# A change to a kernel

A Trainium2 kernel in raw Bass. Each change is traced through the code before it is run; then its result is given, and at the end why.

## The inputs

The reference program's inputs, by name, type and shape:

~~~text
x: float32 [12500, 256]
src: int32 [200000]
dst: int32 [200000]
edge_weight: float32 [200000]
L0_gnn_W: float32 [256, 256]
L0_gnn_b: float32 [256]
L0_gnn_W1: float32 [256, 256]
L0_gnn_b1: float32 [256]
L0_gnn_W2: float32 [256, 256]
L0_gnn_b2: float32 [256]
L0_mix_w_qkv: float32 [256, 768]
L0_mix_b_qkv: float32 [768]
L0_mix_kln_g: float32 [32]
L0_mix_kln_b: float32 [32]
L0_mix_vln_g: float32 [32]
L0_mix_vln_b: float32 [32]
L0_mix_w1: float32 [256, 256]
L0_mix_b1: float32 [256]
L0_mix_w2: float32 [256, 256]
L0_mix_b2: float32 [256]
L0_ffn_gamma: float32 [256]
L0_ffn_beta: float32 [256]
L0_ffn_Wr: float32 [256, 8]
L0_ffn_br: float32 [8]
L0_ffn_W1: float32 [8, 256, 512]
L0_ffn_b1: float32 [8, 512]
L0_ffn_W2: float32 [8, 512, 256]
L0_ffn_b2: float32 [8, 256]
~~~

## The kernel

This version passes the check below. Parts that the changes do not touch are left out, as marked.

~~~python
from contextlib import ExitStack
import concourse.bass as bass
from concourse import mybir
P = 128
N_NODES, D, N_EDGES = 12500, 256, 200000
HEADS, HEADC = 8, 32
N_EXPERTS, HIDDEN = 8, 512
EPS = 1e-5
DC = D // P
HC = HIDDEN // P
BLOCKS = -(-N_NODES // P)
assert BLOCKS % 2 == 0
NODES = BLOCKS * P
PAIRS = BLOCKS // 2
COLS = 16
EDGE_COLS = BLOCKS * COLS
assert EDGE_COLS * P >= N_EDGES
STEP_TILES = 16
STEPS = 104
TILES = STEPS * STEP_TILES
assert TILES >= N_EDGES // P + BLOCKS
SLOTS = COLS + 1
DST_BITS = 14
assert NODES <= 1 << DST_BITS
RING = 4
assert STEPS <= P and STEPS % 2 == 0 and STEPS >= BLOCKS and STEP_TILES % (2 * RING) == 0
HEADS_PER_CHUNK = P // HEADC
# ... lines 28 to 40 stand in the diff
AX = mybir.AxisListType
def start_after(eng, sem, count):
    if not isinstance(count, int) or count > 0:
        eng.wait_ge(sem, count)
class Shared:
    pass
def gps_layer(nc, A, out):
    with ExitStack() as whole:
# ... lines 49 to 51 left out
        def sem(name):
            k.sems.append(nc.alloc_semaphore(name=name))
            return k.sems[-1]
# ... lines 55 to 58 left out
        k.sem, k.phase_done = sem, phase_done
        k.sb = lambda name, shape, dt=F32, ctx=whole: ctx.enter_context(nc.sbuf_tensor(name, shape, dt))
# ... lines 61 to 67 left out
        k.y_rows = nc.dram_tensor("y_rows", [P * X_TILES, D], F32).ap()
        k.iota_row = k.sb("iota_row", [P, P])
        k.ident = k.sb("ident", [P, P])
        k.ones = k.sb("ones", [P, P])
        k.eps = k.sb("eps", [P, 1])
        k.arena = k.sb("arena", [P, 7 * DC * D])
# ... lines 74 to 100 left out
    sb = lambda name, shape, dt=F32: k.sb(name, shape, dt, ctx)
# ... lines 102 to 112 left out
    s.keep = sb("keep", [P, BLOCKS, SLOTS])
    s.onehot = sb("onehot", [P, 2, BLOCKS, SLOTS])
    s.count = sb("count", [P, 2, BLOCKS, SLOTS])
# ... lines 116 to 119 left out
def setup(k, s):
    nc, A = k.nc, k.A
    with ExitStack() as ctx:
        sb = lambda name, shape, dt=F32: k.sb(name, shape, dt, ctx)
# ... lines 124 to 133 left out
        tri = sb("tri", [P, P])
# ... lines 135 to 139 left out
        total_i = sb("total_i", [P, BLOCKS], I32)
        tiles_i = sb("tiles_i", [P, BLOCKS], I32)
        tiles_f = sb("tiles_f", [P, BLOCKS])
        tile_end = sb("tile_end", [P, BLOCKS])
        tile_start = sb("tile_start", [P, BLOCKS])
# ... lines 145 to 159 left out
        prefix_done, wT_ready, wT_copied = k.sem("prefix_done"), k.sem("wT_ready"), k.sem("wT_copied")
# ... lines 161 to 163 left out
        rows = lambda w: w.rearrange("(c p) n -> p c n", p=P)
# ... lines 165 to 348 left out
    ctx = ExitStack()
    with ctx:
        sb = lambda name, shape, dt=F32: k.sb(name, shape, dt, ctx)
# ... lines 352 to 360 left out
        pos = sb("pos", [P, COLS], I32)
        lane = sb("lane", [P, COLS], I32)
# ... lines 363 to 570 left out
def degrees_and_weights(k):
    nc, A = k.nc, k.A
    BUFS = 4
    with ExitStack() as ctx:
        sb = lambda name, shape, dt=F32: k.sb(name, shape, dt, ctx)
# ... lines 576 to 591 left out
        got = [k.sem(f"got{b}") for b in range(BUFS)]
# ... lines 593 to 600 left out
        with nc.Block() as block:
# ... lines 602 to 613 left out
            def _(act):
# ... lines 615 to 617 left out
                for c in range(CHUNKS):
                    act.wait_ge(got[c % BUFS], 16 * (c // BUFS + 1))
                    for t in range(CHUNK):
                        n = c * CHUNK + t
                        act.activation(k.acc[:, n, :], rows_in[:, c % BUFS, t, :], ACT.Copy,
                                       scale=k.dinv[:, n:n + 1]).then_inc(scaled, 1)
            @block.gpsimd
            def _(pool):
                pool.memset(headmask[:, :], 0.0).then_inc(mask_made, 1)
                pool.wait_ge(mask_made, 1)
                for h in range(HEADS_PER_CHUNK):
                    cut = slice(h * HEADC, (h + 1) * HEADC)
                    pool.memset(headmask[cut, cut], 1.0 / N_NODES).then_inc(mask_made, 1)
            @block.vector
            def _(dve):
# ... lines 633 to 639 left out
                dve.tensor_tensor(k.dinv[:, :], inverse[:, :], positive[:, :], ALU.mult).then_inc(dinv_done, 1)
# ... lines 641 to 644 left out
                dve.tensor_scalar(t1[:, :, :], k.vk[:, :, :], hg, None, ALU.mult).then_inc(kv_step, 1)
                dve.tensor_scalar(col[:, :], k.vsum[:, :], hg, None, ALU.mult).then_inc(kv_step, 1)
                dve.tensor_scalar(t3[:, 0, 0:1], hb, float(N_NODES), None, ALU.mult).then_inc(kv_step, 1)
                dve.wait_ge(kv_step, 3)
                dve.scalar_tensor_tensor(out=t2[:, :, :], in0=k.ksum[:, :, :], scalar=hb, in1=t1[:, :, :],
                                         op0=ALU.mult, op1=ALU.add).then_inc(kv_step, 1)
                dve.tensor_scalar(k.vsum[:, :], col[:, :], t3[:, 0, 0:1], None, ALU.add).then_inc(kv_step, 1)
                dve.wait_ge(kv_step, 5)
                for c in range(DC):
                    dve.tensor_tensor(by_head(t1, c), by_head(t2, c), g, ALU.mult).then_inc(kv_step, 1)
                dve.wait_ge(kv_step, 5 + DC)
                for c in range(DC):
                    dve.scalar_tensor_tensor(out=by_head(t3, c), in0=b, scalar=k.vsum[:, c:c + 1], in1=by_head(t1, c),
                                             op0=ALU.mult, op1=ALU.add).then_inc(kv_step, 1)
                dve.wait_ge(kv_step, 5 + 2 * DC)
                dve.wait_ge(mask_made, 1 + HEADS_PER_CHUNK)
                for c in range(DC):
                    dve.tensor_tensor(kvT[:, c, :], t3[:, c, :], headmask[:, :], ALU.mult).then_inc(kvT_done, 1)
# ... lines 663 to 684 left out
def node_phases(k, ctx):
    k.acc = k.sb("acc", [P, BLOCKS, D], F32, ctx)
    degrees_and_weights(k)
    k.phase_done()
# ... lines 689 to 695 stand in the diff
        k.expert_parts = lambda up, down: (
            up[:, 0:DC * HIDDEN].rearrange("p (c n) -> p c n", c=DC), up[:, DC * HIDDEN:UP],
            down[:, 0:HC * D].rearrange("p (c n) -> p c n", c=HC), down[:, HC * D:DOWN])
        k.expert_words = k.sb("expert_words", [P, X_TRIPS], I32, inner)
        k.gb = k.sb("gb", [P, 2, DC], F32, inner)
        k.weights_in = k.nc.alloc_semaphore(name="weights_in")
        k.ids = k.sb("ids", [P, X_TILES + X_UNROLL], I32, inner)
        with ExitStack() as routing:
            k.logits = k.sb("logits", [P, BLOCKS, N_EXPERTS], F32, routing)
# ... lines 705 to 713 left out
def gather_and_mix(k):
    nc, A = k.nc, k.A
    with ExitStack() as ctx:
        sb = lambda name, shape, dt=F32: k.sb(name, shape, dt, ctx)
        recs = sb("recs", [P, TILES + STEP_TILES, 2], I32)
        idx = sb("idx", [P, 2, STEP_TILES], I32)
# ... lines 720 to 722 left out
        rows = sb("rows", [P, STEP_TILES, D])
# ... lines 724 to 733 left out
        recs_in, cleared = k.sem("recs_in"), k.sem("cleared")
        got = [k.sem(f"row_in{t}") for t in range(STEP_TILES)]
        in_x = [k.sem(f"x2_in{h}") for h in range(2)]
        in_xn = [k.sem(f"xn2_in{h}") for h in range(2)]
        part_out = [k.sem(f"part_out{h}") for h in range(2)]
        (idx_done, loci_done, loc_done, ewt_done, pick_done, seg_done, added, xT2_done, xT2_copied, h_done,
         gelu_done, o_done, skip_done, skip2_done, part_done, gather_held) = (
            k.sem(name) for name in ("idx_done loci_done loc_done ewt_done pick_done seg_done added xT2_done xT2_copied h_done "
# ... lines 742 to 747 left out
        with nc.Block() as block:
            @block.sync
            def _(sp):
# ... lines 751 to 754 left out
                with sp.Fori(0, PAIRS) as i:
                    for h in range(2):
# ... lines 757 to 759 left out
                        sp.dma_start(x[:, h:h + 1, :], by_block(A["x"])[:, bass.ds(n + AHEAD, 1), :]).then_inc(in_x[h], 16)
                        sp.dma_start(xn[:, h:h + 1, :],
                                     by_block(k.xn_dram)[:, bass.ds(n + AHEAD, 1), :]).then_inc(in_xn[h], 16)
# ... lines 763 to 770 left out
            def _(pool):
                with pool.Fori(0, STEPS // 2) as i:
                    for h in range(2):
                        pool.wait_ge(idx_done, 2 * i + h + 1)
                        for t in range(STEP_TILES):
                            pool.wait_ge(seg_done, (2 * i + h) * STEP_TILES + t + 1)
                            pool.sem_inc(gather_held, 1)
                            pool.indirect_dma_start(
                                out=rows[:, t, :], out_offset=None, in_=k.table,
                                in_offset=bass.IndirectOffsetOnAxis(idx[:, h, t:t + 1], 0),
                                bounds_check=NODES - 1, oob_is_err=False).then_inc(got[t], 16)
            @block.scalar
            def _(act):
                with act.Fori(0, PAIRS) as i:
                    for h in range(2):
# ... lines 786 to 792 left out
                        for f in range(DC):
                            act.activation(hT[:, f, :], ps_h[:, f * P:(f + 1) * P], ACT.Gelu,
                                           bias=k.mix_c[:, f:f + 1]).then_inc(gelu_done, 1)
# ... lines 796 to 891 left out
def head(k):
# ... lines 893 to 895 left out
    with ExitStack() as ctx:
        sb = lambda name, shape, dt=F32: k.sb(name, shape, dt, ctx)
# ... lines 898 to 920 left out
        def trips(eng, body):
            for i in range(PEELED):
                body(i, [s for s in range(STAGES) if i >= s])
            with eng.Fori(PEELED, PAIRS) as i:
                body(i, range(STAGES))
            for i in range(PAIRS, PAIRS + STAGES - 1):
                body(i, [s for s in range(STAGES) if i - s < PAIRS])
        with nc.Block() as block:
# ... lines 929 to 931 left out
                def body(i, stages):
                    if 2 in stages:
                        j = i - 2
                        sp.wait_ge(xl_done, 2 * j + 2)
                        sp.dma_start(by_block(k.ffn_rows)[:, bass.ds(2 * j, 2), :], xl[:, :, :]).then_inc(rows_out, 16)
                    if 1 in stages:
                        j = i - 1
                        sp.wait_ge(x1_done, j + 1)
                        sp.dma_start(part[:, :, :], by_block(k.part_dram)[:, bass.ds(2 * j + 2, 2), :]).then_inc(in_part, 16)
# ... lines 941 to 944 left out
            def _(act):
# ... lines 946 to 959 left out
                def body(i, stages):
                    if 0 in stages:
                        start_after(act, h7T_done, i)
                        for h in both:
                            act.activation(h7[:, h:h + 1, :], k.acc[:, bass.ds(2 * i + h, 1), :], ACT.Copy,
                                           scale=k.dinv[:, bass.ds(2 * i + h, 1)]).then_inc(h7_done, 1)
                    if 1 in stages:
                        j = i - 1
                        act.wait_ge(hid_done, j + 1)
                        start_after(act, gout_done, j)
                        for f in range(DC):
                            act.activation(rT[:, f, :], halves(ps_h)[:, f, :], ACT.Relu,
                                           bias=k.gcn_c[:, f:f + 1]).then_inc(relu_done, 1)
                    if 2 in stages:
                        j = i - 2
                        act.wait_ge(mv_done, 2 * j + 2)
                        start_after(act, rstd_done, j)
                        act.activation(std[:, :], mv[:, :, 1], ACT.Sqrt, bias=eps2[:, :], scale=1.0 + EPS).then_inc(std_done, 1)
                    if 3 in stages:
                        j = i - 3
                        act.wait_ge(f_done, j + 1)
                        start_after(act, lg_done, j)
                        for c in range(DC):
                            act.activation(fT[:, c, :], halves(ps_f)[:, c, :], ACT.Identity, scale=k.gb[:, 0, c:c + 1],
                                           bias=k.gb[:, 1, c:c + 1]).then_inc(fT_copied, 1)
                    if 0 in stages:
                        act.wait_ge(h7T_done, i + 1)
                        start_after(act, hid_done, i)
                        act.activation(hT[:, :, :], halves(ps_T), ACT.Copy).then_inc(h7T_copied, 1)
                trips(act, body)
            @block.vector
            def _(dve):
                dve.memset(eps2[:, :], EPS * EPS).then_inc(eps2_made, 1)
                dve.wait_ge(consts_in, 64)
                def body(i, stages):
                    if 2 in stages:
                        j = i - 2
                        dve.wait_ge(x1_done, j + 1)
                        dve.sem_inc(held, 1)
                        for h in both:
                            dve.bn_stats(stats[:, h, :], k.acc[:, bass.ds(2 * j + h, 1), :][:, 0, :]).then_inc(stats_done, 1)
                        dve.wait_ge(stats_done, 2 * j + 2)
                        dve.sem_inc(held, 1)
                        for h in both:
                            dve.bn_aggr(mv[:, h, :], stats[:, h, :]).then_inc(mv_done, 1)
                        dve.wait_ge(std_done, j + 1)
                        dve.reciprocal(rstd[:, :], std[:, :]).then_inc(rstd_done, 1)
                        start_after(dve, rows_out, 16 * j)
                        start_after(dve, f_done, j)
                        dve.wait_ge(rstd_done, j + 1)
                        for h in both:
                            dve.tensor_scalar(xl[:, h:h + 1, :], k.acc[:, bass.ds(2 * j + h, 1), :], mv[:, h, 0:1],
                                              rstd[:, h:h + 1], ALU.subtract, ALU.mult).then_inc(xl_done, 1)
                    if 3 in stages:
                        j = i - 3
                        dve.wait_ge(lg_done, j + 1)
                        dve.tensor_tensor(k.logits[:, bass.ds(2 * j, 2), :],
                                          ps_l[:, 0:2 * N_EXPERTS].rearrange("p (h e) -> p h e", h=2),
                                          br[:, :].unsqueeze(1).to_broadcast([P, 2, N_EXPERTS]), ALU.add).then_inc(lgb_done, 1)
                    if 1 in stages:
                        j = i - 1
                        dve.wait_ge(gout_done, j + 1)
                        dve.wait_ge(in_part, 16 * (j + 1))
                        dve.tensor_tensor(k.acc[:, bass.ds(2 * j, 2), :], halves(ps_o), part[:, :, :], ALU.add).then_inc(x1_done, 1)
                trips(dve, body)
            @block.tensor
            def _(pe):
                pe.wait_ge(consts_in, 64)
                def turn(bank, rows):
# ... lines 1029 to 1032 left out
                def body(i, stages):
# ... lines 1034 to 1042 left out
                    if 3 in stages:
# ... lines 1044 to 1046 left out
                        turn(ps_f, xl).then_inc(f_done, 1)
                    if 0 in stages:
                        pe.wait_ge(h7_done, 2 * i + 2)
                        start_after(pe, h7T_copied, i)
                        turn(ps_T, h7).then_inc(h7T_done, 1)
# ... lines 1052 to 1060 left out
                    if 3 in stages:
# ... lines 1062 to 1064 left out
                        for h in both:
                            for c in range(DC):
                                last = pe.matmul(ps_l[:, h * N_EXPERTS:(h + 1) * N_EXPERTS], fT[:, c, h * P:(h + 1) * P],
                                                 wr[:, c, :], start=(c == 0), stop=(c == DC - 1))
                        last.then_inc(lg_done, 1)
                trips(pe, body)
def route(k):
    nc = k.nc
    with ExitStack() as ctx:
        sb = lambda name, shape, dt=F32: k.sb(name, shape, dt, ctx)
        rev = sb("rev", [P, N_EXPERTS])
# ... lines 1076 to 1098 stand in the diff
        tile_e = sb("tile_e", [P, X_TILES + X_UNROLL])
        word = sb("word4", [P, X_TRIPS])
        row_id = sb("row_id", [P, BLOCKS], I32)
# ... lines 1102 to 1120 stand in the diff
        with nc.Block() as block:
            @block.scalar
# ... lines 1123 to 1128 stand in the diff
                pool.memset(keep[:, :, 1:], 1.0).then_inc(made, 1)
                pool.memset(keep[:, :, 0:1], 0.0).then_inc(made, 1)
                pool.iota(tile_no_i[:, :], pattern=[[1, X_TILES + X_UNROLL]], base=0, channel_multiplier=0).then_inc(made, 1)
                pool.iota(row_id[:, :], pattern=[[P, BLOCKS]], base=0, channel_multiplier=1).then_inc(made, 1)
                pool.wait_ge(tri_made, 1)
                pool.affine_select(out=tri[:, :], in_=tri[:, :], compare_op=ALU.is_gt, fill=0.0,
                                   base=0, pattern=[[1, P]], channel_multiplier=-1).then_inc(made, 1)
            @block.vector
            def _(dve):
                steps = [0]
                def after_last(op):
                    op.then_inc(step, 1)
                    steps[0] += 1
                    dve.wait_ge(step, steps[0])
                after_last(dve.tensor_scalar(rev[:, :], k.iota_row[:, 0:N_EXPERTS], -1.0, float(N_EXPERTS), ALU.mult, ALU.add))
                rev_all = rev[:, :].unsqueeze(1).to_broadcast(shape)
                for j in range(TOP):
                    after_last(dve.tensor_reduce(best[:, j, :], logits, AX.X, ALU.max))
# ... lines 1147 to 1156 stand in the diff
                                       ALU.add).then_inc(counted, 1)
                dve.wait_ge(e2_done, 1)
                after_last(dve.tensor_scalar(den[:, :], e2[:, :], 1.0, None, ALU.add))
# ... lines 1160 to 1176 stand in the diff
                dve.tensor_copy(ident_no, row_id[:, :]).then_inc(routed, 1)
                dve.tensor_copy(tile_no, tile_no_i[:, :]).then_inc(routed, 1)
# ... lines 1179 to 1225 stand in the diff
    with ExitStack() as ctx:
        sb = lambda name, shape, dt=F32: k.sb(name, shape, dt, ctx)
        spans = iter(range(0, k.arena.shape[1], D))
        def room(slots, columns):
            taken = [next(spans) for _ in range(slots * columns // D)]
            return k.arena[:, taken[0]:taken[0] + slots * columns].rearrange("p (s n) -> p s n", s=slots)
        xrow = room(X_UNROLL, D)
# ... lines 1233 to 1242 stand in the diff
        (idx_done, x_done, xT_copied, up_copied, down_copied, hid_done, gelu_done, down_done, y_done,
         held) = (
            k.sem("tile_" + name) for name in (
                "idx_done x_done xT_copied up_copied down_copied hid_done gelu_done down_done y_done "
# ... lines 1247 to 1262 stand in the diff
                def body(t, u, i):
                    sp.wait_ge(y_done, t + 1)
                    sp.dma_start(k.y_rows[bass.ds(t * P, P), :], y[:, u % 2, :]).then_inc(y_out[u % 2], 16)
                trips(sp, body)
                for j in range(2):
                    sp.wait_ge(y_out[j], 16 * X_TILES // 2)
            @block.gpsimd
            def _(pool):
                def body(t, u, i):
                    pool.wait_ge(idx_done, t + 1)
                    pool.sem_inc(held, 1)
# ... lines 1274 to 1280 stand in the diff
                    act.wait_ge(x_done, t + 1)
                    start_after(act, hid_done, t - 1)
                    for c in range(DC):
                        act.activation(xT[:, slot, c * P:(c + 1) * P], ps_x[slot][:, c * P:(c + 1) * P], ACT.Identity,
                                       scale=k.gb[:, 0, c:c + 1], bias=k.gb[:, 1, c:c + 1]).then_inc(xT_copied, 1)
                transposed(0, 0)
                def body(t, u, i):
                    slot = u % 2
                    if not (isinstance(t, int) and t + 1 == X_TILES):
                        transposed(t + 1, 1 - slot)
                    act.wait_ge(hid_done, t + 1)
                    start_after(act, down_done, t - 1)
                    for c in range(HC):
                        act.activation(hT[:, slot, c * P:(c + 1) * P], ps_h[slot][:, c * P:(c + 1) * P], ACT.Gelu,
                                       bias=parts[slot][1][:, c:c + 1]).then_inc(gelu_done, 1)
                trips(act, body)
            @block.vector
            def _(dve):
                for u in range(X_UNROLL):
                    dve.tensor_copy(idx[:, u:u + 1], ids[:, u:u + 1]).then_inc(idx_done, 1)
                dve.wait_ge(k.weights_in, 16 * N_WEIGHTS)
                def finish(t, slot, uses):
# ... lines 1303 to 1315 stand in the diff
                    start_after(dve, gelu_done, HC * t)
                    dve.tensor_copy(up_now[:, 1 - slot:2 - slot, :], k.up_all[:, bass.ds(e[1], 1), :]).then_inc(up_copied, 1)
                    dve.wait_ge(x_done, t + 1)
# ... lines 1319 to 1325 stand in the diff
                def turn(t, u, i):
                    pe.wait_ge(got[u], 16 * (i + 1))
                    start_after(pe, xT_copied, DC * (t - 1))
                    for c in range(DC):
                        last = pe.transpose(ps_x[u % 2][:, c * P:(c + 1) * P], xrow[:, u, c * P:(c + 1) * P], k.ident[:, :])
                    last.then_inc(x_done, 1)
                def down(t, slot):
# ... lines 1333 to 1335 left out
                    for c in range(HC):
                        last = pe.matmul(ps_y[slot][:, 0:D], hT[:, slot, c * P:(c + 1) * P], parts[slot][2][:, c, :],
                                         start=(c == 0), stop=(c == HC - 1))
                    last.then_inc(down_done, 1)
                turn(0, 0, 0)
                def body(t, u, i):
                    slot = u % 2
                    if not (isinstance(t, int) and t + 1 == X_TILES):
                        turn(t + 1, (u + 1) % X_UNROLL, i + (u + 1) // X_UNROLL)
                    pe.wait_ge(xT_copied, DC * t + DC)
                    pe.wait_ge(up_copied, t + 1)
                    start_after(pe, gelu_done, HC * (t - 1))
                    for c in range(HC):
                        for d in range(DC):
                            last = pe.matmul(ps_h[slot][:, c * P:(c + 1) * P], parts[slot][0][:, d, c * P:(c + 1) * P],
                                             xT[:, slot, d * P:(d + 1) * P], start=(d == 0), stop=(d == DC - 1))
                    last.then_inc(hid_done, 1)
                    if not (isinstance(t, int) and t == 0):
                        down(t - 1, 1 - slot)
                trips(pe, body)
                down(X_TILES - 1, (X_TILES - 1) % 2)
def combine(k):
    nc = k.nc
    with ExitStack() as ctx:
        sb = lambda name, shape, dt=F32: k.sb(name, shape, dt, ctx)
        idx = sb("idx6", [P, 2, TOP, CHUNK], I32)
        rows = sb("rows6", [P, 2, TOP, CHUNK, D])
        got = [k.sem(f"y_in{h}") for h in range(2)]
# ... lines 1364 to 1412 stand in the diff
    "kln_b": "L0_mix_kln_b", "vln_g": "L0_mix_vln_g", "vln_b": "L0_mix_vln_b", "mix_w1": "L0_mix_w1",
    "mix_b1": "L0_mix_b1", "mix_w2": "L0_mix_w2", "mix_b2": "L0_mix_b2", "gamma": "L0_ffn_gamma",
    "beta": "L0_ffn_beta", "Wr": "L0_ffn_Wr", "br": "L0_ffn_br", "W1": "L0_ffn_W1", "b1": "L0_ffn_b1",
    "W2": "L0_ffn_W2", "b2": "L0_ffn_b2",
# ... lines 1417 to 1440 left out
~~~

## The check

Each version is built for the chip and then run in the instruction-level simulator with its race detector on. The run must end, and the outputs must be finite and agree with the reference within bounds. A version can fail by a data race, a semaphore race, a deadlock, NaN or inf, wrong values, a read of memory that it has not written, or a refusal by the build. The simulator fills memory that was never written with NaN and refuses most reads of bytes that still belong to an earlier tile.

## Change 1, to the kernel above

~~~diff
--- before.py
+++ after.py
@@ -28,13 +28,19 @@
 AHEAD = 2
 TOP = 2
 X_UNROLL = 4
-X_TILES = -(-(BLOCKS * TOP + N_EXPERTS - 1) // X_UNROLL) * X_UNROLL
+HALVES = 2
+HALF = BLOCKS // HALVES
+GROUPS = HALVES * N_EXPERTS
+HALF_TILES = HALF * TOP + N_EXPERTS - 1
+X_TILES = -(-(BLOCKS * TOP + GROUPS - 1) // X_UNROLL) * X_UNROLL
 X_TRIPS = X_TILES // X_UNROLL
 UP = DC * HIDDEN + HC
 DOWN = HC * D + D
 CHUNK = 7
 CHUNKS = BLOCKS // CHUNK
 assert CHUNKS * CHUNK == BLOCKS and CHUNKS % 2 == 0
+HALF_CHUNKS = HALF // CHUNK
+assert HALF_CHUNKS * CHUNK == HALF and HALF_CHUNKS % 2 == 1
 F32, I32, BF16 = mybir.dt.float32, mybir.dt.int32, mybir.dt.bfloat16
 ALU = mybir.AluOpType
 ACT = mybir.ActivationFunctionType
@@ -689,7 +695,7 @@
     gather_and_mix(k)
     k.phase_done()
     k.gate_w = k.sb("gate_w", [P, TOP, BLOCKS], F32, ctx)
-    k.pos = k.sb("pos4", [P, TOP, BLOCKS], I32, ctx)
+    k.pos = k.sb("pos4", [P, HALVES, TOP, HALF], I32, ctx)
     with ExitStack() as inner:
         k.up_all = k.sb("up_all", [P, N_EXPERTS, UP], F32, inner)
         k.down_all = k.sb("down_all", [P, N_EXPERTS, DOWN], F32, inner)
@@ -1076,23 +1082,25 @@
         best = sb("best", [P, TOP, BLOCKS])
         first = sb("first", [P, BLOCKS])
         score = sb("score", [P, BLOCKS, N_EXPERTS])
-        hit = sb("hit", [P, N_EXPERTS, TOP, BLOCKS])
+        hit = sb("hit", [P, GROUPS, TOP, HALF])
         gap = sb("gap", [P, BLOCKS])
         e2, den = gap, first
         tri = sb("tri4", [P, P])
         flat = lambda t: t.rearrange("p e i -> p (e i)")
         hit_flat = hit[:, :, :, :].rearrange("p e j b -> p (e j b)")
-        SLOT = 2 * TOP
-        size = N_EXPERTS * TOP * BLOCKS
-        keep, count = (k.arena[:, n * size:(n + 1) * size].rearrange("p (e i) -> p e i", e=N_EXPERTS) for n in range(2))
+        SLOT = HALVES * TOP
+        LANES_BY_ACT = [f * TOP for f in range(HALVES)]
+        LANES_BY_DVE = [slot for slot in range(SLOT) if slot not in LANES_BY_ACT]
+        size = GROUPS * TOP * HALF
+        keep, count = (k.arena[:, n * size:(n + 1) * size].rearrange("p (e i) -> p e i", e=GROUPS) for n in range(2))
         rest = k.arena[:, 2 * size:]
         place, tile_no = rest[:, 0:TOP * BLOCKS], rest[:, TOP * BLOCKS:TOP * BLOCKS + X_TILES + X_UNROLL]
-        total_i = sb("total4_i", [P, N_EXPERTS], I32)
-        tiles_i = sb("tiles4_i", [P, N_EXPERTS], I32)
-        tiles = sb("tiles4", [P, N_EXPERTS])
-        tile_end = sb("tile4_end", [P, N_EXPERTS])
-        tile_start = sb("tile4_start", [P, N_EXPERTS])
-        base = sb("base4", [P, N_EXPERTS])
+        total_i = sb("total4_i", [P, GROUPS], I32)
+        tiles_i = sb("tiles4_i", [P, GROUPS], I32)
+        tiles = sb("tiles4", [P, GROUPS])
+        tile_end = sb("tile4_end", [P, GROUPS])
+        tile_start = sb("tile4_start", [P, GROUPS])
+        base = sb("base4", [P, GROUPS])
         lane_i = place.bitcast(I32)
         tile_i = sb("tile4", [P, TOP * BLOCKS], I32)
         tile_no_i = sb("tile_no_i", [P, X_TILES + X_UNROLL], I32)
@@ -1102,19 +1110,23 @@
         spare = flat(keep)
         lane, tile, ident_no = (spare[:, n * 256:n * 256 + w] for n, w in enumerate((TOP * BLOCKS, TOP * BLOCKS, BLOCKS)))
         zeros = spare[:, 768:768 + X_TILES]
+        minus_lane = spare[:, 1024:1024 + TOP * BLOCKS]
+        distance = spare[:, 1280:1280 + HALVES * P].rearrange("p (m n) -> p m n", m=HALVES)
         at_lane = hit_flat[:, 0:SLOT * P].rearrange("p (s n) -> p s n", s=SLOT)
         at_tile = hit_flat[:, SLOT * P:SLOT * (P + X_TILES)].rearrange("p (s n) -> p s n", s=SLOT)
         ps_n = k.ps("ps4_n", [P, 512], ctx)
         ps_id = k.ps("ps4_id", [P, 512], ctx)
         (step, gap_done, e2_done, tri_made, made, counted, prefix_done, routed, lane_made, tile_made, placed,
-         all_placed, zeros_made) = (
+         all_placed, zeros_made, lanes_ready, distance_made, act_made) = (
             k.sem("route_" + name) for name in (
                 "step gap_done e2_done tri_made made counted prefix_done routed lane_made tile_made placed "
-                "all_placed zeros_made").split())
+                "all_placed zeros_made lanes_ready distance_made act_made").split())
         shape = [P, BLOCKS, N_EXPERTS]
         per_row = lambda t: t.unsqueeze(2).to_broadcast(shape)
-        by_row = lambda j: hit[:, :, j, :].rearrange("p e b -> p b e")
-        by_expert = lambda t: t[:, :].unsqueeze(2).to_broadcast([P, N_EXPERTS, TOP * BLOCKS])
+        of_half = lambda t, f: t[:, f * HALF:(f + 1) * HALF, :]
+        by_row = lambda f, j: hit[:, f * N_EXPERTS:(f + 1) * N_EXPERTS, j, :].rearrange("p e b -> p b e")
+        by_group = lambda t: t[:, :].unsqueeze(2).to_broadcast([P, GROUPS, TOP * HALF])
+        SPANS = ((0, HALF_TILES), (HALF * TOP, X_TILES))
         hits = hit[:, :, :, :].rearrange("p e j b -> p e (j b)")
         logits = k.logits[:, :, :]
         LOWEST = -3.0e38
@@ -1123,6 +1135,16 @@
             def _(act):
                 act.wait_ge(gap_done, 1)
                 act.activation(e2[:, :], gap[:, :], ACT.Exp).then_inc(e2_done, 1)
+                act.wait_ge(lanes_ready, 1)
+                with act.Fori(0, HALF) as i:
+                    for m, slot in enumerate(LANES_BY_ACT):
+                        f, j = divmod(slot, TOP)
+                        act.activation(distance[:, m, :], k.iota_row[:, :], ACT.Abs,
+                                       bias=minus_lane[:, bass.ds(f * TOP * HALF + j * HALF + i, 1)]).then_inc(distance_made, 1)
+                        act.wait_ge(placed, SLOT * i + slot + 1)
+                        act.wait_ge(distance_made, len(LANES_BY_ACT) * i + m + 1)
+                        act.activation(at_lane[:, slot, :], distance[:, m, :], ACT.Relu, scale=-1.0,
+                                       bias=k.ones[:, 0:1]).then_inc(act_made, 1)
             @block.gpsimd
             def _(pool):
                 pool.memset(tri[:, :], 1.0).then_inc(tri_made, 1)
@@ -1147,10 +1169,11 @@
                     after_last(dve.tensor_tensor(score[:, :, :], logits, per_row(best[:, j, :]), ALU.is_equal))
                     after_last(dve.tensor_tensor(score[:, :, :], score[:, :, :], rev_all, ALU.mult))
                     after_last(dve.tensor_reduce(first[:, :], score[:, :, :], AX.X, ALU.max))
-                    after_last(dve.tensor_tensor(by_row(j), rev_all, per_row(first[:, :]), ALU.is_equal))
-                    if j + 1 < TOP:
-                        after_last(dve.scalar_tensor_tensor(out=logits, in0=by_row(j), scalar=LOWEST, in1=logits,
-                                                            op0=ALU.mult, op1=ALU.add))
+                    for f in range(HALVES):
+                        after_last(dve.tensor_tensor(by_row(f, j), of_half(rev_all, f), of_half(per_row(first[:, :]), f), ALU.is_equal))
+                        if j + 1 < TOP:
+                            after_last(dve.scalar_tensor_tensor(out=of_half(logits, f), in0=by_row(f, j), scalar=LOWEST,
+                                                                in1=of_half(logits, f), op0=ALU.mult, op1=ALU.add))
                 dve.tensor_tensor(gap[:, :], best[:, 1, :], best[:, 0, :], ALU.subtract).then_inc(gap_done, 1)
                 dve.wait_ge(made, 5)
                 dve.tensor_tensor_scan(flat(count[:, :, :]), flat(keep[:, :, :]), flat(hits), 0.0, ALU.mult,
@@ -1160,17 +1183,20 @@
                 after_last(dve.reciprocal(k.gate_w[:, 0, :], den[:, :]))
                 after_last(dve.tensor_tensor(k.gate_w[:, 1, :], k.gate_w[:, 0, :], e2[:, :], ALU.mult))
                 dve.wait_ge(prefix_done, 1)
-                after_last(dve.tensor_scalar(total_i[:, :], ps_n[:, N_EXPERTS:2 * N_EXPERTS], float(P - 1), None, ALU.add))
+                after_last(dve.tensor_scalar(total_i[:, :], ps_n[:, GROUPS:2 * GROUPS], float(P - 1), None, ALU.add))
                 after_last(dve.tensor_scalar(tiles_i[:, :], total_i[:, :], 7, None, ALU.arith_shift_right))
                 after_last(dve.tensor_copy(tiles[:, :], tiles_i[:, :]))
-                after_last(dve.tensor_tensor_scan(tile_end[:, :], k.ones[:, 0:N_EXPERTS], tiles[:, :], 0.0, ALU.mult, ALU.add))
+                after_last(dve.tensor_tensor_scan(tile_end[:, :], k.ones[:, 0:GROUPS], tiles[:, :], 0.0, ALU.mult, ALU.add))
                 after_last(dve.tensor_tensor(tile_start[:, :], tile_end[:, :], tiles[:, :], ALU.subtract))
                 after_last(dve.scalar_tensor_tensor(out=base[:, :], in0=tile_start[:, :], scalar=float(P),
-                                                    in1=ps_n[:, 0:N_EXPERTS], op0=ALU.mult, op1=ALU.add))
-                after_last(dve.tensor_tensor(count[:, :, :], count[:, :, :], by_expert(base), ALU.add))
+                                                    in1=ps_n[:, 0:GROUPS], op0=ALU.mult, op1=ALU.add))
+                after_last(dve.tensor_tensor(count[:, :, :], count[:, :, :], by_group(base), ALU.add))
                 after_last(dve.tensor_tensor(count[:, :, :], count[:, :, :], hits, ALU.mult))
-                after_last(dve.tensor_reduce(place, count[:, :, :].rearrange("p e i -> p i e"), AX.X, ALU.add))
-                pos = k.pos[:, :, :].rearrange("p j b -> p (j b)")
+                for f in range(HALVES):
+                    after_last(dve.tensor_reduce(place[:, f * TOP * HALF:(f + 1) * TOP * HALF],
+                                                 count[:, f * N_EXPERTS:(f + 1) * N_EXPERTS, :].rearrange("p e i -> p i e"),
+                                                 AX.X, ALU.add))
+                pos = k.pos[:, :, :, :].rearrange("p f j b -> p (f j b)")
                 after_last(dve.tensor_scalar(pos, place, -1.0, None, ALU.add))
                 dve.tensor_scalar(lane_i, pos, P - 1, None, ALU.bitwise_and).then_inc(routed, 1)
                 dve.tensor_scalar(tile_i[:, :], pos, 7, None, ALU.logical_shift_right).then_inc(routed, 1)
@@ -1179,47 +1205,59 @@
                 dve.memset(zeros, 0.0).then_inc(zeros_made, 1)
                 dve.wait_ge(routed, 4)
                 after_last(dve.tensor_copy(lane, lane_i))
+                dve.tensor_scalar(minus_lane, lane, -1.0, None, ALU.mult).then_inc(lanes_ready, 1)
                 after_last(dve.tensor_copy(tile, tile_i[:, :]))
-                with dve.Fori(0, PAIRS) as i:
-                    for h in range(2):
+                with dve.Fori(0, HALF) as i:
+                    for f in range(HALVES):
+                        number = ident_no[:, bass.ds(f * HALF + i, 1)]
                         for j in range(TOP):
-                            slot = h * TOP + j
-                            n = j * BLOCKS + 2 * i + h
+                            slot = f * TOP + j
+                            n = f * TOP * HALF + j * HALF + i
                             dve.wait_ge(placed, SLOT * i + slot + 1)
-                            dve.tensor_scalar(at_lane[:, slot, :], k.iota_row[:, :], lane[:, bass.ds(n, 1)],
-                                              ident_no[:, bass.ds(2 * i + h, 1)], ALU.is_equal, ALU.mult).then_inc(lane_made, 1)
-                            dve.tensor_scalar(at_tile[:, slot, :], tile_no[:, 0:X_TILES], tile[:, bass.ds(n, 1)], None,
-                                              ALU.is_equal).then_inc(tile_made, 1)
+                            start, end = SPANS[f]
+                            if slot in LANES_BY_ACT:
+                                dve.tensor_scalar(at_tile[:, slot, 0:end - start], tile_no[:, start:end], tile[:, bass.ds(n, 1)],
+                                                  number, ALU.is_equal, ALU.mult).then_inc(tile_made, 1)
+                            else:
+                                dve.tensor_scalar(at_lane[:, slot, :], k.iota_row[:, :], lane[:, bass.ds(n, 1)],
+                                                  number, ALU.is_equal, ALU.mult).then_inc(lane_made, 1)
+                                dve.tensor_scalar(at_tile[:, slot, 0:end - start], tile_no[:, start:end], tile[:, bass.ds(n, 1)],
+                                                  None, ALU.is_equal).then_inc(tile_made, 1)
                 dve.memset(k.ids[:, X_TILES:], 0).then_inc(routed, 1)
                 dve.wait_ge(all_placed, 1)
                 after_last(dve.tensor_copy(k.ids[:, 0:X_TILES], ps_id[:, 0:X_TILES]))
                 after_last(dve.tensor_scalar(tile_e[:, :], tile_no, tile_start[:, 1:2], None, ALU.is_ge))
-                for e in range(2, N_EXPERTS):
+                for e in range(2, GROUPS):
                     after_last(dve.scalar_tensor_tensor(out=tile_e[:, :], in0=tile_no, scalar=tile_start[:, e:e + 1],
                                                         in1=tile_e[:, :], op0=ALU.is_ge, op1=ALU.add))
                 of = lambda u: tile_e[:, u:u + X_TILES].rearrange("p (i u) -> p i u", u=X_UNROLL)[:, :, 0]
                 after_last(dve.tensor_copy(word[:, :], of(0)))
                 for u in range(1, X_UNROLL + 1):
-                    after_last(dve.scalar_tensor_tensor(out=word[:, :], in0=of(u), scalar=float(N_EXPERTS ** u),
+                    after_last(dve.scalar_tensor_tensor(out=word[:, :], in0=of(u), scalar=float(GROUPS ** u),
                                                         in1=word[:, :], op0=ALU.mult, op1=ALU.add))
                 after_last(dve.tensor_copy(k.expert_words[:, :], word[:, :]))
             @block.tensor
             def _(pe):
                 pe.wait_ge(counted, 1)
                 pe.wait_ge(made, 5)
-                last = count[:, :, TOP * BLOCKS - 1]
-                pe.matmul(ps_n[:, 0:N_EXPERTS], tri[:, :], last, start=True, stop=True)
-                pe.matmul(ps_n[:, N_EXPERTS:2 * N_EXPERTS], k.ones[:, :], last, start=True, stop=True).then_inc(prefix_done, 1)
+                last = count[:, :, TOP * HALF - 1]
+                pe.matmul(ps_n[:, 0:GROUPS], tri[:, :], last, start=True, stop=True)
+                pe.matmul(ps_n[:, GROUPS:2 * GROUPS], k.ones[:, :], last, start=True, stop=True).then_inc(prefix_done, 1)
                 pe.wait_ge(zeros_made, 1)
                 ids = ps_id[:, 0:X_TILES]
                 pe.matmul(ids, zeros[:, 0:P], zeros, start=True, stop=False, skip_group_check=True)
                 pe.sem_inc(placed, SLOT)
-                with pe.Fori(0, PAIRS) as i:
+                by_act = len(LANES_BY_ACT)
+                with pe.Fori(0, HALF) as i:
                     for slot in range(SLOT):
-                        pe.wait_ge(lane_made, SLOT * i + slot + 1)
+                        start, end = SPANS[slot // TOP]
+                        if slot in LANES_BY_ACT:
+                            pe.wait_ge(act_made, by_act * i + LANES_BY_ACT.index(slot) + 1)
+                        else:
+                            pe.wait_ge(lane_made, (SLOT - by_act) * i + LANES_BY_DVE.index(slot) + 1)
                         pe.wait_ge(tile_made, SLOT * i + slot + 1)
-                        pe.matmul(ids, at_lane[:, slot, :], at_tile[:, slot, :], start=False, stop=False,
-                                  skip_group_check=True).then_inc(placed, 1)
+                        pe.matmul(ids[:, start:end], at_lane[:, slot, :], at_tile[:, slot, 0:end - start], start=False,
+                                  stop=False, skip_group_check=True).then_inc(placed, 1)
                 pe.matmul(ids, zeros[:, 0:P], zeros, start=False, stop=True, skip_group_check=True).then_inc(all_placed, 1)
 def experts(k):
     nc, A = k.nc, k.A
@@ -1233,10 +1271,12 @@
         xT = room(2, DC * P)
         hT = room(2, HC * P)
         y = room(2, D)
+        back = room(TOP, D)
         up_now = sb("up_now", [P, 2, UP])
         down_now = sb("down_now", [P, 2, DOWN])
         ids = k.ids
         idx = sb("idx5", [P, X_UNROLL], I32)
+        back_idx = sb("back_idx", [P, TOP], I32)
         ps_x = [k.ps(f"ps5_x{j}", [P, 512], ctx) for j in range(2)]
         ps_h = [k.ps(f"ps5_h{j}", [P, 512], ctx) for j in range(2)]
         ps_y = [k.ps(f"ps5_y{j}", [P, 512], ctx) for j in range(2)]
@@ -1247,16 +1287,34 @@
                 "held").split())
         got = [k.sem(f"xrow_in{u}") for u in range(X_UNROLL)]
         y_out = [k.sem(f"y_out{j}") for j in range(2)]
+        back_in = [k.sem(f"back_in{j}") for j in range(TOP)]
+        back_idx_done, back_added = k.sem("back_idx_done"), k.sem("back_added")
         parts = [k.expert_parts(up_now[:, j, :], down_now[:, j, :]) for j in range(2)]
         N_WEIGHTS = 4 * N_EXPERTS
-        def trips(eng, body):
+        GROUP_BITS = GROUPS.bit_length() - 1
+        assert 1 << GROUP_BITS == GROUPS
+        BACK_FROM = X_TRIPS - (HALF + 1) // 2
+        STORED = BACK_FROM * X_UNROLL // 2
+        assert 2 * STORED >= HALF_TILES and X_UNROLL == 2 * TOP
+        def trips(eng, body, back=None, before_back=None):
+            def beside(c, u, block, tail):
+                if back:
+                    back(c, u % TOP, block, tail)
             for u in range(X_UNROLL):
                 body(u, u, 0)
-            with eng.Fori(1, X_TRIPS - 1) as i:
+            with eng.Fori(1, BACK_FROM) as i:
                 for u in range(X_UNROLL):
                     body(X_UNROLL * i + u, u, i)
+            if before_back:
+                before_back()
+            with eng.Fori(BACK_FROM, X_TRIPS - 1) as i:
+                for u in range(X_UNROLL):
+                    body(X_UNROLL * i + u, u, i)
+                    beside(X_UNROLL * (i - BACK_FROM) + u, u, 2 * (i - BACK_FROM) + u // TOP, False)
             for u in range(X_UNROLL):
                 body(X_TILES - X_UNROLL + u, u, X_TRIPS - 1)
+                if u < TOP:
+                    beside((HALF - 1) * TOP + u, u, HALF - 1, True)
         with nc.Block() as block:
             @block.sync
             def _(sp):
@@ -1274,7 +1332,16 @@
                     pool.indirect_dma_start(out=xrow[:, u, :], out_offset=None, in_=k.ffn_rows,
                                             in_offset=bass.IndirectOffsetOnAxis(idx[:, u:u + 1], 0),
                                             bounds_check=NODES - 1, oob_is_err=False).then_inc(got[u], 16)
-                trips(pool, body)
+                def before_back():
+                    for j in range(2):
+                        pool.wait_ge(y_out[j], 16 * STORED)
+                def gather_back(c, j, block, tail):
+                    pool.wait_ge(back_idx_done, c + 1)
+                    pool.sem_inc(held, 1)
+                    pool.indirect_dma_start(out=back[:, j, :], out_offset=None, in_=k.y_rows[0:HALF_TILES * P, :],
+                                            in_offset=bass.IndirectOffsetOnAxis(back_idx[:, j:j + 1], 0),
+                                            bounds_check=HALF_TILES * P - 1, oob_is_err=False).then_inc(back_in[j], 16)
+                trips(pool, body, gather_back, before_back)
             @block.scalar
             def _(act):
                 def transposed(t, slot):
@@ -1303,13 +1370,13 @@
                     dve.wait_ge(down_done, t + 1)
                     start_after(dve, y_out[slot], 16 * uses)
                     dve.tensor_tensor(y[:, slot, :], ps_y[slot][:, 0:D], parts[slot][3], ALU.add).then_inc(y_done, 1)
-                expert = [dve.snap(dve.value_load(k.expert_words[0:1, 0:1]) & (N_EXPERTS - 1), min_val=0, max_val=N_EXPERTS - 1)]
+                expert = [dve.snap(dve.value_load(k.expert_words[0:1, 0:1]) & (N_EXPERTS - 1))]
                 dve.tensor_copy(up_now[:, 0:1, :], k.up_all[:, bass.ds(expert[0], 1), :]).then_inc(up_copied, 1)
                 def body(t, u, i):
                     slot = u % 2
                     if u == 0:
                         k.word = dve.value_load(k.expert_words[0:1, bass.ds(i, 1)])
-                    e = [dve.snap((k.word >> (3 * v)) & (N_EXPERTS - 1), min_val=0, max_val=N_EXPERTS - 1) for v in (u, u + 1)]
+                    e = [dve.snap((k.word >> (GROUP_BITS * v)) & (N_EXPERTS - 1)) for v in (u, u + 1)]
                     start_after(dve, y_done, t - 1)
                     start_after(dve, down_done, t - 1)
                     dve.tensor_copy(down_now[:, slot:slot + 1, :], k.down_all[:, bass.ds(e[0], 1), :]).then_inc(down_copied, 1)
@@ -1319,7 +1386,20 @@
                     dve.tensor_copy(idx[:, u:u + 1], ids[:, bass.ds(t + X_UNROLL, 1)]).then_inc(idx_done, 1)
                     if not (isinstance(t, int) and t == 0):
                         finish(t - 1, 1 - slot, 2 * i + (u - 1) // 2 if u > 0 else 2 * i - 1)
-                trips(dve, body)
+                def back_indices(j, block):
+                    dve.tensor_copy(back_idx[:, j:j + 1], k.pos[:, 0, j, bass.ds(block, 1)]).then_inc(back_idx_done, 1)
+                def before_back():
+                    for j in range(TOP):
+                        back_indices(j, 0)
+                def add_back(c, j, block, tail):
+                    dve.wait_ge(back_in[j], 16 * (block + 1))
+                    start_after(dve, back_added, c)
+                    here = k.acc[:, bass.ds(block, 1), :]
+                    dve.scalar_tensor_tensor(out=here, in0=back[:, j:j + 1, :], scalar=k.gate_w[:, j, bass.ds(block, 1)],
+                                             in1=here, op0=ALU.mult, op1=ALU.add).then_inc(back_added, 1)
+                    if not tail:
+                        back_indices(j, block + 1)
+                trips(dve, body, add_back, before_back)
                 finish(X_TILES - 1, (X_TILES - 1) % 2, X_TILES // 2 - 1)
             @block.tensor
             def _(pe):
@@ -1364,49 +1444,60 @@
         idx_done, added, out_done, held = (k.sem("combine_" + n) for n in "idx_done added out_done held".split())
         out_v = k.out.rearrange("(t p) d -> p t d", p=P)
         OPS = TOP * CHUNK
+        def chunks(eng, body):
+            with eng.Fori(0, HALF_CHUNKS // 2) as turn:
+                for h in range(2):
+                    body(2 * turn + h, h, turn)
+            body(HALF_CHUNKS - 1, 0, HALF_CHUNKS // 2)
         with nc.Block() as block:
             @block.sync
             def _(sp):
-                with sp.Fori(0, CHUNKS) as c:
+                sp.dma_start(out_v[:, 0:HALF, :], k.acc[:, 0:HALF, :]).then_inc(out_done, 16)
+                def body(c, h, turn):
                     sp.wait_ge(added, OPS * (c + 1))
-                    sp.dma_start(out_v[:, bass.ds(c * CHUNK, CHUNK), :], k.acc[:, bass.ds(c * CHUNK, CHUNK), :]).then_inc(out_done, 16)
-                sp.wait_ge(out_done, 16 * CHUNKS)
+                    cut = bass.ds(HALF + c * CHUNK, CHUNK)
+                    sp.dma_start(out_v[:, cut, :], k.acc[:, cut, :]).then_inc(out_done, 16)
+                chunks(sp, body)
+                sp.wait_ge(out_done, 16 * (1 + HALF_CHUNKS))
             @block.gpsimd
             def _(pool):
-                with pool.Fori(0, CHUNKS // 2) as i:
-                    for h in range(2):
-                        pool.wait_ge(idx_done, 2 * i + h + 1)
-                        pool.sem_inc(held, 1)
-                        for j in range(TOP):
-                            for b in range(CHUNK):
-                                pool.indirect_dma_start(
-                                    out=rows[:, h, j, b, :], out_offset=None, in_=k.y_rows,
-                                    in_offset=bass.IndirectOffsetOnAxis(idx[:, h, j, b:b + 1], 0),
-                                    bounds_check=P * X_TILES - 1, oob_is_err=False).then_inc(got[h], 16)
+                def body(c, h, turn):
+                    pool.wait_ge(idx_done, c + 1)
+                    pool.sem_inc(held, 1)
+                    for j in range(TOP):
+                        for b in range(CHUNK):
+                            pool.indirect_dma_start(
+                                out=rows[:, h, j, b, :], out_offset=None, in_=k.y_rows,
+                                in_offset=bass.IndirectOffsetOnAxis(idx[:, h, j, b:b + 1], 0),
+                                bounds_check=P * X_TILES - 1, oob_is_err=False).then_inc(got[h], 16)
+                chunks(pool, body)
             @block.vector
             def _(dve):
                 def indices(h, c):
-                    dve.tensor_copy(idx[:, h, :, :], k.pos[:, :, bass.ds(c * CHUNK, CHUNK)]).then_inc(idx_done, 1)
-                def add(h, c, turn):
+                    dve.tensor_copy(idx[:, h, :, :], k.pos[:, 1, :, bass.ds(c * CHUNK, CHUNK)]).then_inc(idx_done, 1)
+                def add(c, h, turn):
                     dve.wait_ge(got[h], 16 * OPS * (turn + 1))
                     for j in range(TOP):
                         if j > 0:
                             dve.wait_ge(added, OPS * c + CHUNK * j)
                         for b in range(CHUNK):
-                            n = c * CHUNK + b
+                            n = HALF + c * CHUNK + b
                             here = k.acc[:, bass.ds(n, 1), :]
                             dve.scalar_tensor_tensor(out=here, in0=rows[:, h, j, b:b + 1, :],
                                                      scalar=k.gate_w[:, j, bass.ds(n, 1)], in1=here, op0=ALU.mult,
                                                      op1=ALU.add).then_inc(added, 1)
+                def add_and_go_on(c, h, turn):
+                    add(c, h, turn)
+                    dve.wait_ge(added, OPS * (c + 1))
+                    indices(h, c + 2)
                 for h in range(2):
                     indices(h, h)
-                with dve.Fori(0, CHUNKS // 2 - 1) as i:
+                with dve.Fori(0, HALF_CHUNKS // 2 - 1) as turn:
                     for h in range(2):
-                        add(h, 2 * i + h, i)
-                        dve.wait_ge(added, OPS * (2 * i + h + 1))
-                        indices(h, 2 * i + h + 2)
-                for h in range(2):
-                    add(h, CHUNKS - 2 + h, CHUNKS // 2 - 1)
+                        add_and_go_on(2 * turn + h, h, turn)
+                add_and_go_on(HALF_CHUNKS - 3, 0, HALF_CHUNKS // 2 - 1)
+                add(HALF_CHUNKS - 2, 1, HALF_CHUNKS // 2 - 1)
+                add(HALF_CHUNKS - 1, 0, HALF_CHUNKS // 2)
 _NAMES = {
     "gnn_W": "L0_gnn_W", "gnn_b": "L0_gnn_b", "gnn_W1": "L0_gnn_W1", "gnn_b1": "L0_gnn_b1", "gnn_W2": "L0_gnn_W2",
     "gnn_b2": "L0_gnn_b2", "w_qkv": "L0_mix_w_qkv", "b_qkv": "L0_mix_b_qkv", "kln_g": "L0_mix_kln_g",
~~~

### Trace

1. Hunks in order.
 - Constants: with BLOCKS 98, HALF 49, GROUPS 16, HALF_TILES 105, X_TILES = ceil(211/4)*4 = 212, X_TRIPS 53, HALF_CHUNKS 7.
 - `k.pos` becomes [P, 2, 2, 49].
 - `route`: `hit`, `keep`, `count` are regrouped; `minus_lane` and `distance` are new; semaphores `lanes_ready`, `distance_made`, `act_made` are new.
 - `route`, scalar engine: Abs and Relu build `at_lane` slots 0 and 2.
 - `route`, vector engine: selection per half, group totals, a HALF-trip loop with `SPANS`, words in base 16.
 - `route`, tensor engine: the `ps_n` columns widen; matmuls go into `ids[:, start:end]`.
 - `experts`: `back`, `back_idx`, `back_in`, `back_idx_done`, `back_added`; `trips` is split at BACK_FROM; pool and vector gain `before_back` and back steps; snaps lose their bounds.
 - `combine`: only half 1 remains, with the output of half 0 sent at the start.

2. Arena in `route`: does the new layout fit 7*2*256 = 3584 columns? `size` = 16*2*49 = 1568, so `keep` and `count` take 3136. `place` 196 plus `tile_no` 216 is 412 of the remaining 448. In `spare`, `zeros` is 768..980, `minus_lane` 1024..1220, `distance` 1280..1536, below 1568. `at_lane` 512 plus `at_tile` 848 is 1360 of 1568. No two overlap.

3. Index order in `route`: `place` for half f comes from `count[:, f * N_EXPERTS:(f + 1) * N_EXPERTS, :]`, whose inner order is (j b). The loop uses n = f*98 + j*49 + i, and the block number is f*49 + i. These agree. Half 0 holds 49*128*2 = 98*128 picks, hence 98 to 105 tiles. Spans (0,105) and (98,212) cover both halves.

4. Placement semaphores, trip 0: `placed` starts at 4, so slots 0..3 (needs 1..4) may be written. In trip 1 slot 0 needs 5, one matmul, which is the read of slot 0 in trip 0. In trip 48 slot 2 needs 195, which means 191 matmuls, slot 2 of trip 47. PE needs `act_made` 2i+1 and 2i+2, and `lane_made` 2i+1 and 2i+2; each producer supplies exactly those. ACT reads `minus_lane` after `lanes_ready` and each `distance` after its own `distance_made`. Could the next Abs overwrite `distance` too early? ScalarE is a strict FIFO, and the write follows the reading Relu with another waited-on Abs between.

5. Values: 1 - |p - lane| clipped by Relu is 1 or 0, and `number` now multiplies `at_tile` for those slots. The opening matmul sets the bits of columns 0:212, so narrower later writes accumulate. The Trainium skill states that a write without the first flag adds where the bit is set. The word is below 16^5 = 2^20, exact in fp32.

6. Experts arena: `xrow` 4, `xT` 2, `hT` 4, `y` 2, `back` 2 spans of 256, 14 of 14. The last room just fits.
 SBUF bytes visible in this phase: acc 100352, up_all 32896, down_all 40960, arena 14336, up_now 8224, down_now 10240, three constants 1536, eps 4, gate_w 784, pos 784, expert_words 212, gb 16, ids 864, idx and back_idx 24, and 392 for dinv at one column per block. The sum is 211624 of about 212992. Growth from the change is 48 bytes; unprinted tensors prevent a total.

7. The split of `trips`: BACK_FROM = 53 - 25 = 28 and STORED = 28*4//2 = 56. The first four tiles are t = 0..3, `eng.Fori(1, BACK_FROM)` runs t = 4..111, then `before_back()`, then trips 28..51 (t = 112..207), then t = 208..211. Back counts: 24*4 = 96 in the loop plus two in the tail give c = 0..97, blocks 0..48. The counts are complete.

8. Question: can pool's `pool.wait_ge(y_out[j], 16 * STORED)` be met at that place? It needs 896 on each of `y_out[0]` and `y_out[1]`, so tiles 0..111 must all be stored. Pool's body for t gathers the rows of tile t: `pool.wait_ge(idx_done, t + 1)` and `.then_inc(got[u], 16)`. At `before_back` pool has issued tiles 0..111, and `got[0]` ends at 28*16 = 448.

9. PE at t = 111 (u = 3, i = 27) first calls `turn(t + 1, (u + 1) % X_UNROLL, i + (u + 1) // X_UNROLL)` = turn(112, 0, 28). That begins with `pe.wait_ge(got[u], 16 * (i + 1))`, which is `got[0]` >= 464. Only pool's gather of tile 112 can add the missing 16, and it stands after `before_back` in pool's stream.
 `down(t - 1, 1 - slot)` for tile 110 stands at the end of that same PE body, and down(111) is in the body of t = 112. So `down_done` stops at 110 (tiles 0..109).

10. Could the store of 110 come by another path? DVE's `finish` waits `down_done, t + 1`, and for tile 110 that is 111. `y_done` therefore stops at 110, and sync's `sp.wait_ge(y_done, t + 1)` holds for tile 110. `y_out[0]` has tiles 0,2,..,108, 55 stores = 880; `y_out[1]` likewise has 880. Both are below 896.
 The cycle is pool -> y_out -> sync -> y_done -> DVE -> down_done -> PE -> got[0] -> pool. No other increment of `got[0]` or `y_out` is printed; `y_out` comes from sync's store and `got` from pool. The assertion `2 * STORED >= HALF_TILES` only bounds 112 against 105 and does not see the pipeline's lead.

11. Remaining places. `back` is rewritten by pool only after `back_idx_done` c+1, which DVE issues after the `back_added` step for the same j; `start_after(dve, back_added, c)` orders the two adds of a block. Combine chunks: adds at c = 0..6, indices up to c = 6 (HALF_CHUNKS - 3 + 2). `added` reaches 98 with OPS 14, as sync asks. The early store reads `acc` blocks 0..48 while combine writes only blocks from 49.

12. The routing checks close and nothing before trip 28 of the experts stage shows a fault. The stall in steps 8 to 10 depends on no timing: the wait demands tiles 110 and 111 while PE cannot finish 110 until pool gathers 112. The forecast is a hang in the experts stage, ahead of any output comparison.

Verdict before the run: it deadlocks (chance of passing: 3 in 100).

### Result

The version deadlocked.

~~~text
DeadlockException: Deadlock detected!
simulate(): machine quiescent with 5 timeline(s) still parked — deadlock:
  Core 0: DVE waits for PE, PE waits for PL, PL waits for SP, SP waits for DVE.
  The program has branches, so an instruction said to be still to come may never run.
  Core 0: DVE is stuck at I-7315 (FusedRegOps, just before kernel.py:1372): tile_down_done (Sem108) is 110 and must be >= 111. PE I-6046 (Matmult, kernel.py:1417) adds 1 on each pass of its loop, and PE is stuck in that loop at I-6117; 12 more instructions would add to it.
  Core 0: PE is stuck at I-6117 (RegisterAlu, just before kernel.py:1410): xrow_in0 (Sem111) is 448 and must be >= 464. PL I-4970 (DMACopy, kernel.py:1332) would add 16, but comes 6 instructions after I-4956, where PL is stuck; 1 more instruction would add to it.
  Core 0: PL is stuck at I-4956 (EventSemaphore, just after kernel.py:1332): y_out0 (Sem115) is 880 and must be >= 896. SP I-4804 (DMACopy, kernel.py:1323) adds 16 on each pass of its loop, and SP is stuck in that loop at I-7280; 5 more instructions would add to it.
  Core 0: SP is stuck at I-7280 (FusedRegOps, just before kernel.py:1323): tile_y_done (Sem109) is 110 and must be >= 111. DVE I-5428 (TensorTensor, kernel.py:1372) adds 1 on each pass of its loop, and DVE is stuck in that loop at I-7315; 12 more instructions would add to it.
  ... the rest is left out
~~~

## Trying a fix

Steps 8 to 10 found this cycle: PL holds `y_out0` at 880 of 896, PE `xrow_in0` at 448 of 464, DVE `tile_down_done` and SP `tile_y_done` at 110 of 111. `STORED` must cover the 105 half-0 tiles without demanding tiles 110 and 111.

~~~diff
--- before.py
+++ after.py
@@ -1295,6 +1295,6 @@
         assert 1 << GROUP_BITS == GROUPS
         BACK_FROM = X_TRIPS - (HALF + 1) // 2
-        STORED = BACK_FROM * X_UNROLL // 2
-        assert 2 * STORED >= HALF_TILES and X_UNROLL == 2 * TOP
+        STORED = (HALF_TILES + 1) // 2
+        assert HALF_TILES <= 2 * STORED <= BACK_FROM * X_UNROLL - 2 and X_UNROLL == 2 * TOP
         def trips(eng, body, back=None, before_back=None):
             def beside(c, u, block, tail):
~~~

`STORED` becomes 53, so pool waits for 848 on each `y_out`, below the 880 reached without tile 112. Tiles 0 to 105 are then stored, all that the back gathers read. Later increments may pass 848, but `finish` starts each reuse of a slot only after its earlier stores, so they stay ordered. The risk left is in the back steps and `combine`, which have not run; by trace their counts close. Chance of passing: 86 in 100.

The patched version passed the check.

The pass confirms that the cycle is gone and that the back steps and `combine` close in the simulator; the patched version was not run on a chip. The patch cures the fault: pool still waits for every store that its gathers of half 0 may read, and it gives up none of the planned overlap. The new upper bound in the assertion guards the pipeline's lead, but no run tested that bound alone.

## Why change 1 failed

The deciding rule comes from the code: a wait can be met only by work that does not depend on what follows it in its own stream. Before the change pool's stream in `experts` had no wait on stores, and the gathers from `y_rows` stood in `combine`, after sync's final waits on `y_out`. The Trainium skill's page on debugging hangs lists unsatisfiable semaphore waits as a cause, so a chip would likely hang too (not run).

The trace in hindsight. The forecast of a hang in the experts stage was right, and steps 8 to 10, which decided it, hold. Step 6 left its space total open because of unprinted tensors; the result settles that the build found room. Step 11's checks of the back adds and of `combine` were not reached in the failing run; the patched version passed with those lines unchanged.

To carry over. When a wait on finished results is put into the stream that feeds a software pipeline, count how many results can finish with only the inputs issued before the wait, including each consumer's prefetch of the next item. An assertion that the count covers the data needed does not show that it is reachable.
